# A change to a kernel

A Trainium2 kernel in Tile. Each change is traced through the code before it is run; then its result is given, and at the end why.

## The inputs

From the reference program:

~~~python
kernel_name = 'mk_sandwich_d1_jaxref_r8_e87f48'
~~~

The reference program's inputs, by name, type and shape:

~~~text
L0_attn_hidden_states: float32 [1, 2048, 256]
L0_attn_Wqkv_w: float32 [4096, 256]
L0_attn_Wqkv_b: float32 [4096]
L0_attn_lambda_q1: float32 [128]
L0_attn_lambda_k1: float32 [128]
L0_attn_lambda_q2: float32 [128]
L0_attn_lambda_k2: float32 [128]
L0_attn_subln_w: float32 [256]
L0_attn_out_w: float32 [256, 2048]
L0_attn_out_b: float32 [256]
L0_ffn_SU_ug: float32 [256]
L0_ffn_SU_dp: float32 [1024]
L0_ffn_Wscale_ug: float32 [2048]
L0_ffn_Wscale_dp: float32 [256]
L0_ffn_W_up: float32 [1024, 256]
L0_ffn_W_gate: float32 [1024, 256]
L0_ffn_W_down: float32 [256, 1024]
~~~

## The kernel

This version passes the check below.

~~~python
import math
from contextlib import ExitStack
import concourse.bass as bass
import concourse.tile as tile
from concourse import mybir
from concourse.bass import ts
from concourse.masks import make_causal_mask, make_identity
from concourse._compat import with_exitstack
F32 = mybir.dt.float32
AF = mybir.ActivationFunctionType
ALU = mybir.AluOpType
AX = mybir.AxisListType
PSUM = bass.MemoryType.PSUM
P = 128
S = 2048
HID = 256
H = 16
KV = 8
D = 128
NPAIR = H // 2
NG = KV // 2
INTER = 1024
NT = S // P
NB = S // 512
NFC = INTER // P
NS = S // 256
EPS = 1e-5
LAMBDA_INIT = 0.8 - 0.6 * math.exp(-0.3 * 1)
SCALE = D ** (-0.5)
LAG = 3
MASKED = -1e30
LOWEST = -3e38
C_QKB = 0
C_SUBLN = 24
C_SUUG = 26
C_SUDP = 28
C_WSUG = 36
NCOL = 52
@with_exitstack
def kernel_body(
    ctx: ExitStack,
    tc: tile.TileContext,
    x: bass.AP,
    wqkvT: bass.AP,
    vbias: bass.AP,
    lams: bass.AP,
    outwT: bass.AP,
    outb: bass.AP,
    cols: bass.AP,
    wscale_dp: bass.AP,
    wupT: bass.AP,
    wgateT: bass.AP,
    wdownT: bass.AP,
    had: bass.AP,
    out: bass.AP,
):
    nc = tc.nc
    const = ctx.enter_context(tc.tile_pool(name="const", bufs=1))
    ident = const.tile([P, P], F32, name="ident")
    make_identity(nc, ident)
    mask = const.tile([P, P], F32, name="mask")
    make_causal_mask(nc, mask, MASKED)
    mhalf = const.tile([P, 4], F32, name="mhalf")
    nc.gpsimd.memset(mhalf, -0.5)
    colv = const.tile([P, NCOL], F32, name="colv")
    hadm = const.tile([P, P], F32, name="hadm")
    outb_bc = const.tile([P, HID], F32, name="outb_bc")
    nlam = const.tile([P, 1], F32, name="nlam")
    acc = const.tile([P, NT, HID], F32, name="acc")
    def rstd_of(pool, src, n, tag):
        st = pool.tile([P, 4, 6], F32, tag="st" + tag, name="st" + tag)
        mv = pool.tile([P, 4, 2], F32, tag="mv" + tag, name="mv" + tag)
        for t in range(n):
            nc.vector.bn_stats(st[:, t, :], src[:, t, :])
            nc.vector.bn_aggr(mv[:, t, :], st[:, t, :])
        ve = pool.tile([P, 4], F32, tag="ve" + tag, name="ve" + tag)
        nc.vector.tensor_scalar(ve[:, :n], mv[:, :n, 1], EPS, None, ALU.add)
        rstd = pool.tile([P, 4], F32, tag="rs" + tag, name="rs" + tag)
        nc.gpsimd.tensor_tensor(rstd[:, :n], ve[:, :n], mhalf[:, :n], ALU.pow)
        return mv, rstd
    def normalise(dst, src, mv, rstd, t):
        nc.vector.tensor_scalar(
            dst, src, mv[:, t, 0:1], rstd[:, t : t + 1], ALU.subtract, ALU.mult
        )
    x4 = x.rearrange("(b t p) d -> b p t d", p=P, t=4)
    x2 = x.rearrange("(b t p) d -> b p t d", p=P, t=2)
    outv = out.rearrange("(b t p) d -> b p t d", p=P, t=2)
    with ExitStack() as actx:
        ep = actx.enter_context(tc.tile_pool(name="ep", bufs=3))
        op = actx.enter_context(tc.tile_pool(name="op", bufs=2))
        sm = actx.enter_context(tc.tile_pool(name="sm", bufs=4))
        wop = actx.enter_context(tc.tile_pool(name="wop", bufs=1))
        qkp = actx.enter_context(tc.tile_pool(name="qkp", bufs=1))
        dram = actx.enter_context(tc.tile_pool(name="dram", bufs=4, space=bass.MemoryType.DRAM))
        ps_s = actx.enter_context(tc.tile_pool(name="ps_s", bufs=3, space=PSUM))
        ps_o = actx.enter_context(tc.tile_pool(name="ps_o", bufs=2, space=PSUM))
        actx.enter_context(tc.manual_schedule())
        heads = [qkp.tile([P, S], F32, name=f"h{j}") for j in range(6)]
        qT, kT = heads[:4], heads[4:]
        vt = qkp.tile([P, NT, HID], F32, name="v")
        xstack = ExitStack()
        xtp = xstack.enter_context(tc.tile_pool(name="xtp", bufs=1, side="right"))
        xnT = xtp.tile([P, 2, S], F32, name="xnT")
        wsrc = wqkvT.rearrange("(c p) o -> p c o", p=P)
        loaded = {}
        def load_qkv(g, engine, pieces=1):
            wq = xtp.tile([P, 2, 1024], F32, tag="wq", name=f"wq_{g}")
            vb = xtp.tile([P, 256], F32, tag="vb", name=f"vb_{g}")
            step = 512 // pieces
            for lo in range(0, 512, step):
                engine.dma_start(
                    wq[:, :, lo : lo + step], wsrc[:, :, g * 512 + lo : g * 512 + lo + step]
                )
            for lo, at in ((512, 2048 + g * 256), (768, 3072 + g * 256)):
                engine.dma_start(wq[:, :, lo : lo + 256], wsrc[:, :, at : at + 256])
            nc.gpsimd.dma_start(vb, vbias[:, ts(g, 256)].to_broadcast([P, 256]))
            loaded[g] = wq, vb
        wos = {}
        def load_wo(g):
            wo = wop.tile([P, 2, 2, HID], F32, tag="wo", name=f"wo_{g}")
            nc.gpsimd.dma_start(
                wo.rearrange("p h c o -> p (h c) o"),
                outwT[ts(g, 512), :].rearrange("(k p) o -> p k o", p=P),
            )
            wos[g] = wo
        def scale_wo(g):
            for c in range(2):
                nc.vector.tensor_scalar(
                    wos[g][:, :, c, :],
                    wos[g][:, :, c, :],
                    colv[:, C_SUBLN + c : C_SUBLN + c + 1],
                    1.0 - LAMBDA_INIT,
                    ALU.mult,
                    ALU.mult,
                )
        def project_heads(g, nb, j2, both=True):
            wq, _ = loaded[g]
            cols4 = ts(nb, 512)
            pp = ps_s.tile([P, 1024], F32, tag="sc", name=f"pp_{g}_{nb}_{j2}")
            for h in range(2):
                j = 2 * j2 + h
                for c in range(2):
                    nc.tensor.matmul(
                        pp[:, ts(h, 512)],
                        lhsT=wq[:, c, ts(j, P)],
                        rhs=xnT[:, c, cols4],
                        start=(c == 0),
                        stop=(c == 1),
                    )
            for h in range(2):
                j = 2 * j2 + h
                col = g * 4 + j if j < 4 else H + g * 2 + j - 4
                bias = colv[:, C_QKB + col : C_QKB + col + 1]
                dst = heads[j][:, cols4]
                if h == 0 or not both:
                    nc.scalar.activation(dst, pp[:, ts(h, 512)], AF.Identity, bias=bias)
                else:
                    nc.vector.tensor_scalar(dst, pp[:, ts(h, 512)], bias, None, ALU.add)
        def project_values(g, nb):
            wq, vb = loaded[g]
            pp = ps_s.tile([P, 1024], F32, tag="sc", name=f"pv_{g}_{nb}")
            for t in range(4):
                for c in range(2):
                    nc.tensor.matmul(
                        pp[:, ts(t, 256)],
                        lhsT=xnT[:, c, ts(nb * 4 + t, P)],
                        rhs=wq[:, c, 768:1024],
                        start=(c == 0),
                        stop=(c == 1),
                    )
            nc.vector.tensor_tensor(
                vt[:, ts(nb, 4), :],
                pp.rearrange("p (t e) -> p t e", e=256),
                vb.unsqueeze(1).to_broadcast([P, 4, 256]),
                ALU.add,
            )
        class Unit:
            def __init__(self, g, i, ps):
                self.g, self.i, self.ps = g, i, ps
                self.np = len(ps)
                self.nk = i + 1
                self.L = self.nk * P
                self.ng = self.nk if self.np == 2 else (self.nk + 1) // 2
                self.n = f"{g}_{i}_{ps[0]}"
            def half(self, h):
                return [(h, 0), (h, 1)] if self.np == 2 else [(0, h)]
        def begin(u):
            u.es = [ep.tile([P, S], F32, tag=f"e{m}", name=f"e{m}_{u.n}", bufs=2 + m) for m in range(2)]
            u.mx = sm.tile([P, 4, 2], F32, tag="mx", name=f"mx_{u.n}")
            u.last = sm.tile([P, 4], F32, tag="last", name=f"last_{u.n}")
            u.nb = sm.tile([P, 4], F32, tag="nb", name=f"nb_{u.n}")
            u.d = sm.tile([P, 2, 2], F32, tag="d", name=f"d_{u.n}")
        def scores(u, half):
            for a, m in u.half(half):
                k0 = 2 * a + m
                p = u.ps[a]
                e = u.es[m][:, a * u.L : (a + 1) * u.L]
                nch = (u.L + 1023) // 1024
                best = LOWEST
                for c in range(nch):
                    w = min(1024, u.L - c * 1024)
                    sc = ps_s.tile([P, 1024], F32, tag="sc", name=f"sc_{u.n}_{k0}_{c}")
                    for lo in range(0, w, 512):
                        ww = min(512, w - lo)
                        nc.tensor.matmul(
                            sc[:, lo : lo + ww],
                            lhsT=qT[2 * p + m][:, ts(u.i, P)],
                            rhs=kT[m][:, c * 1024 + lo : c * 1024 + lo + ww],
                            start=True,
                            stop=True,
                        )
                    full = w if c < nch - 1 else w - P
                    if full:
                        nc.vector.tensor_scalar(
                            e[:, c * 1024 : c * 1024 + full],
                            sc[:, :full],
                            1.0,
                            best,
                            ALU.mult,
                            ALU.max,
                            accum_out=u.mx[:, k0, c : c + 1],
                        )
                        best = u.mx[:, k0, c : c + 1]
                    if c == nch - 1:
                        nc.vector.tensor_tensor_reduce(
                            e[:, u.L - P : u.L],
                            sc[:, full : full + P],
                            mask,
                            1.0,
                            best,
                            ALU.add,
                            ALU.max,
                            accum_out=u.last[:, k0 : k0 + 1],
                        )
            lo, hi = (2 * half, 2 * half + 2) if u.np == 2 else (half, half + 1)
            nc.vector.tensor_scalar(u.nb[:, lo:hi], u.last[:, lo:hi], -SCALE, None, ALU.mult)
        def exponentials(u, half):
            for a, m in u.half(half):
                e = u.es[m][:, a * u.L : (a + 1) * u.L]
                nc.scalar.activation(
                    e,
                    e,
                    AF.Exp,
                    bias=u.nb[:, 2 * a + m : 2 * a + m + 1],
                    scale=SCALE,
                    accum_out=u.d[:, a, m : m + 1],
                )
        def pad(u):
            if u.np == 1 and u.nk % 2:
                nc.gpsimd.memset(u.es[0][:, u.L : u.L + P], 0.0)
        def combine(u):
            d1, d2 = u.d[:, : u.np, 0], u.d[:, : u.np, 1]
            r2 = sm.tile([P, 2], F32, tag="r2", name=f"r2_{u.n}")
            nc.vector.reciprocal(r2[:, : u.np], d2)
            cf = sm.tile([P, 2], F32, tag="cf", name=f"cf_{u.n}")
            nc.vector.scalar_tensor_tensor(
                cf[:, : u.np], d1, nlam, r2[:, : u.np], ALU.mult, ALU.mult
            )
            u.ed = sm.tile([P, 2], F32, tag="ed", name=f"ed_{u.n}", bufs=8)
            for a in range(u.np):
                e0, e1 = (u.es[m][:, a * u.L : (a + 1) * u.L] for m in range(2))
                nc.vector.scalar_tensor_tensor(
                    e0, e1, cf[:, a : a + 1], e0, ALU.mult, ALU.add
                )
            turn(u)
            nc.vector.scalar_tensor_tensor(
                u.ed[:, : u.np], d1, EPS, d1, ALU.mult, ALU.mult
            )
        def turn(u):
            e, x = u.es
            ng = u.ng
            xv = x[:, : 256 * ng].rearrange("p (g a c r) -> p r g a c", a=4, g=ng, r=2)
            order = "p (r g a c) -> p r g a c" if u.np == 2 else "p (g r a c) -> p r g a c"
            ev = e[:, : 256 * ng].rearrange(order, g=ng, r=2, a=4)
            for r in range(2):
                nc.vector.transpose(xv[:, r], ev[:, r])
            dr = dram.tile([NT // 2, 4, 32, 4, 64], F32, tag="dr", name=f"dr_{u.n}")
            nc.sync.dma_start(
                dr[:ng].rearrange("g b q a w -> (b q) g (a w)"),
                x[:, : 256 * ng].rearrange("p (g w) -> p g w", g=ng),
            )
            u.pt = ep.tile([P, S], F32, tag="pt", name=f"pt_{u.n}")
            for a in range(4):
                nc.sync.dma_start(
                    u.pt[ts(a, 32), : 256 * ng].rearrange("p (k w) -> p k w", w=64),
                    dr[:ng, :, :, a, :].rearrange("g b q w -> q (g b) w"),
                )
        def values(u):
            po = ps_o.tile([P, 512], F32, tag="o", name=f"po_{u.n}")
            ptv = u.pt[:, : 256 * u.ng].rearrange("p (g q r) -> p g r q", q=P, r=2)
            for a in range(u.np):
                for kc in range(u.nk):
                    g, r = (kc, a) if u.np == 2 else (kc // 2, kc % 2)
                    nc.tensor.matmul(
                        po[:, ts(a, HID)],
                        lhsT=ptv[:, g, r, :],
                        rhs=vt[:, kc, :],
                        start=(kc == 0),
                        stop=(kc == u.i),
                    )
            u.osb = op.tile([P, 512], F32, tag="osb", name=f"osb_{u.n}")
            nc.scalar.copy(u.osb[:, : u.np * HID], po[:, : u.np * HID])
            junk = op.tile([P, HID], F32, tag="junk", name=f"junk_{u.n}", bufs=1)
            u.ss = sm.tile([P, 2], F32, tag="ss", name=f"ss_{u.n}")
            for a in range(u.np):
                nc.scalar.activation(
                    junk, u.osb[:, ts(a, HID)], AF.Square, accum_out=u.ss[:, a : a + 1]
                )
        def inverse(u):
            w = sm.tile([P, 2], F32, tag="u", name=f"u_{u.n}")
            nc.vector.scalar_tensor_tensor(
                w[:, : u.np], u.ss[:, : u.np], 1.0 / 256.0, u.ed[:, : u.np], ALU.mult, ALU.add
            )
            u.f = sm.tile([P, 2], F32, tag="f", name=f"f_{u.n}")
            nc.gpsimd.tensor_tensor(u.f[:, : u.np], w[:, : u.np], mhalf[:, : u.np], ALU.pow)
        def turn_out(u):
            pt = ps_o.tile([P, 512], F32, tag="o", name=f"pot_{u.n}")
            for c in range(2 * u.np):
                nc.tensor.transpose(pt[:, ts(c, P)], u.osb[:, ts(c, P)], ident)
            u.oT = op.tile([P, 512], F32, tag="oT", name=f"oT_{u.n}")
            nc.scalar.copy(u.oT[:, : u.np * HID], pt[:, : u.np * HID])
        def project_out(u):
            u.po = ps_o.tile([P, 512], F32, tag="o", name=f"pout_{u.n}")
            for a in range(u.np):
                for c in range(2):
                    nc.tensor.matmul(
                        u.po[:, ts(a, HID)],
                        lhsT=u.oT[:, ts(2 * a + c, P)],
                        rhs=wos[u.g][:, u.ps[a], c, :],
                        start=(c == 0),
                        stop=(c == 1),
                    )
        def accumulate(u):
            for a in range(u.np):
                before = outb_bc if u.g == 0 and u.ps[a] == 0 else acc[:, u.i, :]
                nc.vector.scalar_tensor_tensor(
                    acc[:, u.i, :], u.po[:, ts(a, HID)], u.f[:, a : a + 1], before, ALU.mult, ALU.add
                )
        pstack = ExitStack()
        xin = pstack.enter_context(tc.tile_pool(name="xin", bufs=3, side="right"))
        xsm = pstack.enter_context(tc.tile_pool(name="xsm", bufs=2, side="right"))
        xts = []
        for b in range(NB):
            xt = xin.tile([P, 4, HID], F32, tag="xt", name=f"xt_{b}")
            nc.sync.dma_start(xt, x4[b])
            xts.append(xt)
        nc.gpsimd.dma_start(colv, cols)
        load_qkv(0, nc.scalar, pieces=2)
        def norm_in(b):
            xt = xts[b]
            mv, rstd = rstd_of(xsm, xt, 4, "x")
            for t in range(4):
                normalise(xt[:, t, :], xt[:, t, :], mv, rstd, t)
        def turn_in(b):
            xt = xts[b]
            pst = ps_s.tile([P, 1024], F32, tag="sc", name=f"pst_{b}").rearrange(
                "p (c q) -> p c q", c=2
            )
            for t in range(4):
                for c in range(2):
                    nc.tensor.transpose(pst[:, c, ts(t, P)], xt[:, t, ts(c, P)], ident)
            nc.scalar.copy(xnT[:, 0, ts(b, 512)], pst[:, 0])
            nc.vector.tensor_copy(xnT[:, 1, ts(b, 512)], pst[:, 1])
        lt = xsm.tile([P, 4, D], F32, tag="lt", name="lt", bufs=1)
        def load_lambdas():
            nc.gpsimd.dma_start(
                lt.rearrange("p k d -> p (k d)"), lams.to_broadcast([P, 4 * D])
            )
            load_wo(0)
            nc.gpsimd.dma_start(outb_bc, outb.to_broadcast([P, HID]))
            nc.gpsimd.dma_start(hadm, had)
        def lambdas():
            ls = xsm.tile([P, 2], F32, tag="ls", name="ls", bufs=1)
            for k in range(2):
                nc.vector.tensor_mul(lt[:, 2 * k, :], lt[:, 2 * k, :], lt[:, 2 * k + 1, :])
            nc.vector.tensor_reduce(
                ls, lt.rearrange("p (k two) d -> p k two d", two=2)[:, :, 0, :], AX.X, ALU.add
            )
            le = xsm.tile([P, 2], F32, tag="le", name="le", bufs=1)
            nc.scalar.activation(le, ls, AF.Exp)
            nc.vector.scalar_tensor_tensor(
                nlam, le[:, 1:2], LAMBDA_INIT, le[:, 0:1], ALU.subtract, ALU.subtract
            )
            scale_wo(0)
        ffn = {}
        def load_ffn():
            xstack.close()
            ffw = actx.enter_context(tc.tile_pool(name="ffw", bufs=1, side="right"))
            ffn["up"] = ffw.tile([P, 2, INTER], F32, name="wup")
            ffn["gate"] = ffw.tile([P, 2, INTER], F32, name="wgate")
            ffn["down"] = ffw.tile([P, NFC, HID], F32, name="wdown")
            nc.gpsimd.dma_start(ffn["up"], wupT.rearrange("(c p) f -> p c f", p=P))
            nc.gpsimd.dma_start(ffn["gate"], wgateT.rearrange("(c p) f -> p c f", p=P))
            nc.gpsimd.dma_start(ffn["down"], wdownT.rearrange("(c p) o -> p c o", p=P))
            ffn["tmp_stack"] = ExitStack()
            ffn["tmp"] = ffn["tmp_stack"].enter_context(
                tc.tile_pool(name="fold", bufs=1, side="right")
            )
            ffn["wsd"] = ffn["tmp"].tile([P, HID], F32, name="wsd")
            nc.gpsimd.dma_start(ffn["wsd"], wscale_dp.to_broadcast([P, HID]))
        def mix_in(which):
            w = ffn[which]
            sd = ffn["tmp"].tile([P, 2, INTER], F32, tag="t0", name=f"sd_{which}")
            nc.vector.tensor_add(sd[:, 0, :], w[:, 0, :], w[:, 1, :])
            nc.vector.tensor_sub(sd[:, 1, :], w[:, 0, :], w[:, 1, :])
            ffn["mixed"] = sd
        def fold_in(which):
            w, sd = ffn[which], ffn["mixed"]
            for c in range(2):
                pf = ps_s.tile([P, 1024], F32, tag="sc", name=f"pf_{which}_{c}")
                for k in range(2):
                    nc.tensor.matmul(
                        pf[:, ts(k, 512)],
                        lhsT=hadm,
                        rhs=sd[:, c, ts(k, 512)],
                        start=True,
                        stop=True,
                    )
                nc.vector.tensor_scalar(
                    w[:, c, :],
                    pf,
                    colv[:, C_SUUG + c : C_SUUG + c + 1],
                    1.0 / 16.0,
                    ALU.mult,
                    ALU.mult,
                )
        def mix_down(n):
            h = 1 << n
            src = ffn["mixed"] if n else ffn["down"]
            bt = ffn["tmp"].tile([P, NFC, HID], F32, tag=f"t{n % 2}", name=f"bt{n}")
            sv = src.rearrange("p (g two h) o -> p g two (h o)", two=2, h=h)
            dv = bt.rearrange("p (g two h) o -> p g two (h o)", two=2, h=h)
            nc.vector.tensor_add(dv[:, :, 0, :], sv[:, :, 0, :], sv[:, :, 1, :])
            nc.vector.tensor_sub(dv[:, :, 1, :], sv[:, :, 0, :], sv[:, :, 1, :])
            ffn["mixed"] = bt
            if n == 2:
                nc.vector.tensor_scalar(ffn["wsd"], ffn["wsd"], 1.0 / 32.0, None, ALU.mult)
        def fold_down(q):
            src = ffn["mixed"]
            pf = ps_s.tile([P, 1024], F32, tag="sc", name=f"pfd_{q}")
            for k in range(2):
                nc.tensor.matmul(
                    pf[:, ts(k, 512)],
                    lhsT=hadm,
                    rhs=src[:, 4 * q + 2 * k : 4 * q + 2 * k + 2, :],
                    start=True,
                    stop=True,
                )
            for k in range(4):
                j = 4 * q + k
                nc.vector.scalar_tensor_tensor(
                    ffn["down"][:, j, :],
                    pf[:, ts(k, HID)],
                    colv[:, C_SUDP + j : C_SUDP + j + 1],
                    ffn["wsd"],
                    ALU.mult,
                    ALU.mult,
                )
        def open_ffn():
            ffn["tmp_stack"].close()
            ffn["p"] = actx.enter_context(tc.tile_pool(name="fp", bufs=3, side="right"))
        def load_x(b):
            ffn["xr", b] = ffn["p"].tile([P, 2, HID], F32, tag="xr", name=f"xr_{b}", bufs=2)
            nc.gpsimd.dma_start(ffn["xr", b], x2[b])
        def front1(b):
            ffn["ln", b] = rstd_of(ffn["p"], acc[:, ts(b, 2), :], 2, "a")
        def front2(b):
            y = acc[:, ts(b, 2), :]
            for t in range(2):
                normalise(y[:, t, :], y[:, t, :], *ffn["ln", b], t)
            nc.vector.tensor_add(y, ffn["xr", b], y)
            ffn["ln", b] = rstd_of(ffn["p"], y, 2, "b")
        def front3(b):
            for t in range(2):
                normalise(ffn["xr", b][:, t, :], acc[:, 2 * b + t, :], *ffn["ln", b], t)
        def turn_ffn(b):
            xr = ffn["xr", b]
            tx = ps_o.tile([P, 512], F32, tag="o", name=f"tx_{b}")
            for c in range(2):
                for t in range(2):
                    nc.tensor.transpose(tx[:, ts(2 * c + t, P)], xr[:, t, ts(c, P)], ident)
            xnT = ffn["p"].tile([P, 2, 256], F32, tag="fxnT", name=f"fxnT_{b}", bufs=2)
            nc.scalar.copy(xnT.rearrange("p c q -> p (c q)"), tx)
            ffn["xnT", b] = xnT
        def hidden(b, k):
            ps = ps_s.tile([P, 1024], F32, tag="sc", name=f"gu_{b}_{k}")
            xnT = ffn["xnT", b]
            for j in range(2):
                fc = 2 * k + j
                for n, which in enumerate(("gate", "up")):
                    for c in range(2):
                        nc.tensor.matmul(
                            ps[:, ts(2 * j + n, 256)],
                            lhsT=ffn[which][:, c, ts(fc, P)],
                            rhs=xnT[:, c, :],
                            start=(c == 0),
                            stop=(c == 1),
                        )
            for j in range(2):
                fc = 2 * k + j
                pg, pu = ps[:, ts(2 * j, 256)], ps[:, ts(2 * j + 1, 256)]
                wsu = colv[:, C_WSUG + fc : C_WSUG + fc + 1]
                wsg = colv[:, C_WSUG + NFC + fc : C_WSUG + NFC + fc + 1]
                hT = ffn["p"].tile([P, 256], F32, tag="hT", name=f"hT_{b}_{fc}", bufs=11)
                nc.scalar.activation(hT, pg, AF.Sigmoid, scale=wsg)
                nc.vector.scalar_tensor_tensor(hT, pg, wsg, hT, ALU.mult, ALU.mult)
                nc.vector.scalar_tensor_tensor(hT, pu, wsu, hT, ALU.mult, ALU.mult)
                ffn["hT", b, fc] = hT
        def back(b):
            pd = ps_o.tile([P, 2, HID], F32, tag="o", name=f"pd_{b}")
            for t in range(2):
                for fc in range(NFC):
                    nc.tensor.matmul(
                        pd[:, t, :],
                        lhsT=ffn["hT", b, fc][:, ts(t, P)],
                        rhs=ffn["down"][:, fc, :],
                        start=(fc == 0),
                        stop=(fc == NFC - 1),
                    )
            ffn["pd", b] = pd
        def finish1(b, lo=0, n=2):
            ffn["ln", b, lo] = rstd_of(ffn["p"], ffn["pd", b][:, lo : lo + n, :], n, "c")
        def finish2(b, lo=0, n=2):
            tag, bufs = ("xr", 2) if lo else ("y", 1)
            z = ffn["p"].tile([P, 2, HID], F32, tag=tag, name=f"y_{b}_{lo}", bufs=bufs)[:, :n, :]
            for t in range(n):
                normalise(z[:, t, :], ffn["pd", b][:, lo + t, :], *ffn["ln", b, lo], t)
            nc.vector.tensor_add(z, z, acc[:, 2 * b + lo : 2 * b + lo + n, :])
            nc.sync.dma_start(outv[b][:, lo : lo + n, :], z)
        def ffn_pieces():
            for b in range(NS - 1, -1, -1):
                prev, nxt = b + 1 < NS, b > 0
                if nxt:
                    load_x(b - 1)
                yield hidden(b, 0)
                if nxt:
                    front2(b - 1)
                if prev:
                    yield back(b + 1)
                    finish1(b + 1)
                yield hidden(b, 1)
                if nxt:
                    front3(b - 1)
                if prev:
                    finish2(b + 1)
                yield hidden(b, 2)
                if nxt:
                    turn_ffn(b - 1)
                    if b > 1:
                        front1(b - 2)
                yield hidden(b, 3)
            back(0)
            for lo in range(2):
                finish1(0, lo, 1)
                finish2(0, lo, 1)
        pieces = ffn_pieces()
        def ffn_piece():
            next(pieces, None)
        units = []
        for g in range(NG):
            short = [Unit(g, i, (0, 1)) for i in range(NT // 2)]
            long = [Unit(g, i, (p,)) for i in range(NT // 2, NT) for p in range(2)]
            if g == 0:
                units += short + long
            else:
                units += [
                    Unit(g, i, (p,)) for i in range(NT - 1, NT // 2 - 1, -1) for p in range(2)
                ] + short[::-1]
        place = {(u.g, u.i, u.ps[0]): k for k, u in enumerate(units)}
        before, mid, between, after = {}, {}, {}, {}
        def put(where, step, f, *args, **kw):
            where.setdefault(step, []).append(lambda: f(*args, **kw))
        def put_block(where, steps, g, nb, parts, both=True):
            for step, part in zip(steps, parts):
                if part == 3:
                    put(where, step, project_values, g, nb)
                else:
                    put(where, step, project_heads, g, nb, part, both=both)
        put(before, 0, norm_in, 0)
        put(before, 0, load_lambdas)
        put(before, 0, turn_in, 0)
        put_block(before, [0] * 2, 0, 0, [2, 0], both=False)
        put(before, 0, norm_in, 1)
        put(before, 0, turn_in, 1)
        put_block(before, [0] * 2, 0, 0, [1, 3], both=False)
        put(before, 0, norm_in, 2)
        put_block(mid, [0] * 2, 0, 1, [0, 1], both=False)
        put(between, 0, turn_in, 2)
        put_block(between, [0] * 2, 0, 1, [2, 3], both=False)
        put(between, 0, lambdas)
        put(mid, 1, norm_in, 3)
        put_block(mid, [1] * 2, 0, 2, [0, 1], both=False)
        put_block(between, [1, 1], 0, 2, [2, 3], both=False)
        put(mid, 2, turn_in, 3)
        put_block(between, [2, 3, 3, 4], 0, 3, range(4), both=False)
        put(after, 4, pstack.close)
        for g in range(1, NG):
            end = place[g, NT - 1, 0]
            put(after, end - 12, load_qkv, g, nc.sync)
            put(after, end + LAG, load_wo, g)
            put(mid, end + LAG + 1, scale_wo, g)
            if g == 1:
                for nb in range(3):
                    put_block(between, [end + 5 - 2 * nb, end + 6 - 2 * nb], g, nb, [0, 1])
                put_block(before, [end] * 2, g, 3, [0, 1])
                for nb in range(4):
                    put_block(before, [end], g, nb, [2])
                    put_block(after, [end + 2], g, nb, [3])
            else:
                put_block(between, [end - 5, end - 4, end - 4, end - 3], g, 3, range(4))
                put_block(between, [end - 3, end - 3, end - 2, end - 2], g, 2, range(4))
                put_block(between, [end - 2, end - 1, end - 1], g, 1, range(3))
                put_block(after, [end - 1, end], g, 1, [3])
                put_block(before, [end], g, 0, [2])
                put_block(between, [end, end + 1], g, 0, [0, 1])
                put_block(after, [end + 2], g, 0, [3])
        last = len(units)
        first = place[NG - 1, NT - 1, 0]
        put(after, first + 3, load_ffn)
        put(after, first + 5, mix_in, "up")
        put(after, first + 6, fold_in, "up")
        put(after, first + 6, mix_in, "gate")
        put(after, first + 7, fold_in, "gate")
        for n in range(3):
            put(after, first + 8 + n, mix_down, n)
        put(after, first + 11, fold_down, 0)
        put(after, first + 12, fold_down, 1)
        put(after, first + 12, open_ffn)
        put(after, first + 12, load_x, NS - 1)
        for j, part in enumerate((front1, front2, front3)):
            put(after, first + 14 + j, part, NS - 1)
        put(after, first + 16, front1, NS - 2)
        put(before, last - 5, turn_ffn, NS - 1)
        for where, step, count in (
            *((w, last - 4 + j, 1) for j in range(4) for w in (between, after)),
            *((w, last + j, 1) for j in range(LAG + 1) for w in (before, between)),
            (after, last + LAG + 1, 6 * NS),
        ):
            for _ in range(count):
                put(where, step, ffn_piece)
        at = lambda k: units[k] if 0 <= k < len(units) else None
        for step in range(len(units) + LAG + 2):
            for f in before.get(step, ()):
                f()
            new, mixed = at(step), at(step - 1)
            ripe, out1, out2 = at(step - LAG), at(step - LAG - 1), at(step - LAG - 2)
            if new:
                begin(new)
                scores(new, 0)
                exponentials(new, 0)
            if out1:
                inverse(out1)
            if out2:
                accumulate(out2)
            if mixed:
                combine(mixed)
            for f in mid.get(step, ()):
                f()
            if new:
                pad(new)
                scores(new, 1)
            if out1:
                turn_out(out1)
            for f in between.get(step, ()):
                f()
            if ripe:
                values(ripe)
            if new:
                exponentials(new, 1)
            if out1:
                project_out(out1)
            for f in after.get(step, ()):
                f()
def _hadamard(n):
    import numpy as np
    h = np.ones((1, 1), np.float32)
    while len(h) < n:
        h = np.block([[h, h], [h, -h]])
    return np.ascontiguousarray(h, dtype=np.float32)
def kernel(**inputs):
    import numpy as np
    import concourse.bacc as bacc
    from concourse.bass_utils import run_bass_kernel_spmd
    a = {k: np.asarray(v) for k, v in inputs.items()}
    at, ff = "L0_attn_", "L0_ffn_"
    def columns(v):
        return v.reshape(-1, P).T
    def row(*vs):
        return np.ascontiguousarray(np.concatenate([v.reshape(1, -1) for v in vs], axis=1))
    xin = a[at + "hidden_states"]
    qkvb = a[at + "Wqkv_b"]
    nqk = (H + KV) * D
    arrays = {
        "x": xin.reshape(S, HID),
        "wqkvT": a[at + "Wqkv_w"].T,
        "vbias": row(qkvb[nqk:]),
        "lams": row(*(a[at + "lambda_" + n] for n in ("q1", "k1", "q2", "k2"))),
        "outwT": a[at + "out_w"].T,
        "outb": row(a[at + "out_b"]),
        "cols": np.concatenate(
            [
                columns(v)
                for v in (
                    qkvb[:nqk],
                    a[at + "subln_w"],
                    a[ff + "SU_ug"],
                    a[ff + "SU_dp"],
                    a[ff + "Wscale_ug"],
                )
            ],
            axis=1,
        ),
        "wscale_dp": row(a[ff + "Wscale_dp"]),
        "wupT": a[ff + "W_up"].T,
        "wgateT": a[ff + "W_gate"].T,
        "wdownT": a[ff + "W_down"].T,
        "had": _hadamard(P),
    }
    nc = bacc.Bacc("TRN2", target_bir_lowering=False, num_devices=1)
    feeds, args = {}, []
    for name, v in arrays.items():
        v = np.ascontiguousarray(v)
        feeds[f"in_{name}"] = v
        args.append(
            nc.dram_tensor(f"in_{name}", v.shape, mybir.dt.from_np(v.dtype), kind="ExternalInput").ap()
        )
    args.append(nc.dram_tensor("out_0", (S, HID), F32, kind="ExternalOutput").ap())
    with tile.TileContext(nc) as tc:
        kernel_body(tc, *args)
    r = run_bass_kernel_spmd(nc, [feeds], core_ids=[0])
    return r.results[0]["out_0"].reshape(xin.shape)
~~~

## The check

Each version is built for the chip and then run in the instruction-level simulator with its race detector on. The run must end, and the outputs must be finite and agree with the reference within bounds. A version can fail by a data race, a semaphore race, a deadlock, NaN or inf, wrong values, a read of memory that it has not written, or a refusal by the build. The simulator fills memory that was never written with NaN and refuses most reads of bytes that still belong to an earlier tile. Tile gives a tile its slot at its first write; tiles of one tag take their slots in the order in which the code first writes them, while other ready work may be reordered; a deadlock over slots is found when the kernel is built.

## Change 1, to the kernel above

~~~diff
--- before.py
+++ after.py
@@ -62,6 +62,8 @@
     make_causal_mask(nc, mask, MASKED)
     mhalf = const.tile([P, 4], F32, name="mhalf")
     nc.gpsimd.memset(mhalf, -0.5)
+    ones = const.tile([P, 1], F32, name="ones")
+    nc.gpsimd.memset(ones, 1.0)
     colv = const.tile([P, NCOL], F32, name="colv")
     hadm = const.tile([P, P], F32, name="hadm")
     outb_bc = const.tile([P, HID], F32, name="outb_bc")
@@ -286,46 +288,51 @@
                     dr[:ng, :, :, a, :].rearrange("g b q w -> q (g b) w"),
                 )
         def values(u):
-            po = ps_o.tile([P, 512], F32, tag="o", name=f"po_{u.n}")
-            ptv = u.pt[:, : 256 * u.ng].rearrange("p (g q r) -> p g r q", q=P, r=2)
-            for a in range(u.np):
+            u.po = ps_o.tile([P, 512], F32, tag="o", name=f"po_{u.n}")
+            po = u.po[:, : u.np * HID].rearrange("e (c q) -> e c q", c=2)
+            ptv = u.pt[:, : 256 * u.ng].rearrange("p (g w) -> p g w", w=256)
+            for c in range(2):
                 for kc in range(u.nk):
-                    g, r = (kc, a) if u.np == 2 else (kc // 2, kc % 2)
+                    if u.np == 2:
+                        rhs = ptv[:, kc, :]
+                    else:
+                        rhs = ptv[:, kc // 2, :].rearrange("p (q r) -> p r q", r=2)[:, kc % 2, :]
                     nc.tensor.matmul(
-                        po[:, ts(a, HID)],
-                        lhsT=ptv[:, g, r, :],
-                        rhs=vt[:, kc, :],
+                        po[:, c, :],
+                        lhsT=vt[:, kc, ts(c, P)],
+                        rhs=rhs,
                         start=(kc == 0),
                         stop=(kc == u.i),
                     )
-            u.osb = op.tile([P, 512], F32, tag="osb", name=f"osb_{u.n}")
-            nc.scalar.copy(u.osb[:, : u.np * HID], po[:, : u.np * HID])
-            junk = op.tile([P, HID], F32, tag="junk", name=f"junk_{u.n}", bufs=1)
-            u.ss = sm.tile([P, 2], F32, tag="ss", name=f"ss_{u.n}")
+            u.oT = op.tile([P, 2, 2, P], F32, tag="oT", name=f"oT_{u.n}")
+            sq = op.tile([P, 2, 2, P], F32, tag="sq", name=f"sq_{u.n}", bufs=1)
+            u.sq = op.tile([P, 2, P], F32, tag="s2", name=f"s2_{u.n}")
+            pov = po.rearrange("e c (q a) -> e c a q", a=u.np)
+            for c in range(2):
+                nc.scalar.copy(u.oT[:, c, : u.np, :], pov[:, c])
+                nc.scalar.activation(sq[:, c, : u.np, :], pov[:, c], AF.Square)
+            nc.gpsimd.tensor_tensor(
+                u.sq[:, : u.np, :], sq[:, 0, : u.np, :], sq[:, 1, : u.np, :], ALU.add
+            )
+        def sum_squares(u):
             for a in range(u.np):
-                nc.scalar.activation(
-                    junk, u.osb[:, ts(a, HID)], AF.Square, accum_out=u.ss[:, a : a + 1]
+                nc.tensor.matmul(
+                    u.po[:, a : a + 1], lhsT=u.sq[:, a, :], rhs=ones, start=True, stop=True
                 )
         def inverse(u):
             w = sm.tile([P, 2], F32, tag="u", name=f"u_{u.n}")
             nc.vector.scalar_tensor_tensor(
-                w[:, : u.np], u.ss[:, : u.np], 1.0 / 256.0, u.ed[:, : u.np], ALU.mult, ALU.add
+                w[:, : u.np], u.po[:, : u.np], 1.0 / 256.0, u.ed[:, : u.np], ALU.mult, ALU.add
             )
             u.f = sm.tile([P, 2], F32, tag="f", name=f"f_{u.n}")
             nc.gpsimd.tensor_tensor(u.f[:, : u.np], w[:, : u.np], mhalf[:, : u.np], ALU.pow)
-        def turn_out(u):
-            pt = ps_o.tile([P, 512], F32, tag="o", name=f"pot_{u.n}")
-            for c in range(2 * u.np):
-                nc.tensor.transpose(pt[:, ts(c, P)], u.osb[:, ts(c, P)], ident)
-            u.oT = op.tile([P, 512], F32, tag="oT", name=f"oT_{u.n}")
-            nc.scalar.copy(u.oT[:, : u.np * HID], pt[:, : u.np * HID])
         def project_out(u):
-            u.po = ps_o.tile([P, 512], F32, tag="o", name=f"pout_{u.n}")
+            u.pout = ps_o.tile([P, 512], F32, tag="o", name=f"pout_{u.n}")
             for a in range(u.np):
                 for c in range(2):
                     nc.tensor.matmul(
-                        u.po[:, ts(a, HID)],
-                        lhsT=u.oT[:, ts(2 * a + c, P)],
+                        u.pout[:, ts(a, HID)],
+                        lhsT=u.oT[:, c, a, :],
                         rhs=wos[u.g][:, u.ps[a], c, :],
                         start=(c == 0),
                         stop=(c == 1),
@@ -334,7 +341,7 @@
             for a in range(u.np):
                 before = outb_bc if u.g == 0 and u.ps[a] == 0 else acc[:, u.i, :]
                 nc.vector.scalar_tensor_tensor(
-                    acc[:, u.i, :], u.po[:, ts(a, HID)], u.f[:, a : a + 1], before, ALU.mult, ALU.add
+                    acc[:, u.i, :], u.pout[:, ts(a, HID)], u.f[:, a : a + 1], before, ALU.mult, ALU.add
                 )
         pstack = ExitStack()
         xin = pstack.enter_context(tc.tile_pool(name="xin", bufs=3, side="right"))
@@ -475,7 +482,7 @@
                 normalise(ffn["xr", b][:, t, :], acc[:, 2 * b + t, :], *ffn["ln", b], t)
         def turn_ffn(b):
             xr = ffn["xr", b]
-            tx = ps_o.tile([P, 512], F32, tag="o", name=f"tx_{b}")
+            tx = ps_s.tile([P, 1024], F32, tag="sc", name=f"tx_{b}")[:, :512]
             for c in range(2):
                 for t in range(2):
                     nc.tensor.transpose(tx[:, ts(2 * c + t, P)], xr[:, t, ts(c, P)], ident)
@@ -507,7 +514,7 @@
                 nc.vector.scalar_tensor_tensor(hT, pu, wsu, hT, ALU.mult, ALU.mult)
                 ffn["hT", b, fc] = hT
         def back(b):
-            pd = ps_o.tile([P, 2, HID], F32, tag="o", name=f"pd_{b}")
+            pd = ps_s.tile([P, 2, 512], F32, tag="sc", name=f"pd_{b}")[:, :, :HID]
             for t in range(2):
                 for fc in range(NFC):
                     nc.tensor.matmul(
@@ -538,11 +545,10 @@
                 if prev:
                     yield back(b + 1)
                     finish1(b + 1)
+                    finish2(b + 1)
                 yield hidden(b, 1)
                 if nxt:
                     front3(b - 1)
-                if prev:
-                    finish2(b + 1)
                 yield hidden(b, 2)
                 if nxt:
                     turn_ffn(b - 1)
@@ -649,26 +655,26 @@
                 scores(new, 0)
                 exponentials(new, 0)
             if out1:
-                inverse(out1)
+                sum_squares(out1)
             if out2:
                 accumulate(out2)
             if mixed:
                 combine(mixed)
+            if out1:
+                inverse(out1)
             for f in mid.get(step, ()):
                 f()
             if new:
                 pad(new)
                 scores(new, 1)
-            if out1:
-                turn_out(out1)
             for f in between.get(step, ()):
                 f()
+            if out1:
+                project_out(out1)
             if ripe:
                 values(ripe)
             if new:
                 exponentials(new, 1)
-            if out1:
-                project_out(out1)
             for f in after.get(step, ()):
                 f()
 def _hadamard(n):
~~~

### Trace

1. Hunks in order.
   - `ones` [P,1] joins `const`, with a Pool memset.
   - `values` swaps operands: `lhsT=vt`, `rhs=ptv`, output in `u.po` split by c. Tags `osb` and `junk` go; `sq` (bufs=1) and `s2` arrive; `oT` becomes [P,2,2,P].
   - `sum_squares` writes columns 0..np-1 of `u.po`; `inverse` reads them; `turn_out` goes.
   - `project_out` and `accumulate` use `u.pout`.
   - `tx` and `pd` move from tag `o` (2 slots, one bank each) to `sc` (3 slots, two banks each).
   - `finish2(b+1)` moves directly behind `finish1(b+1)`.
   - In a step, `sum_squares` goes before `accumulate`, `inverse` after `combine`, and `project_out` before `values`.

2. Shapes in `values`, pair unit. `pt` holds per g 256 columns in (q r) order, where the old view took r = a. The new `rhs=ptv[:, kc, :]` streams all 256, so `po[:, c, :]` gets column 2q+a. The view `"e c (q a) -> e c a q"` undoes exactly that. The contraction is over k partitions in both `vt` and `pt`, and the output partition is e within half c. For c=0 the output is columns 0..255, for c=1 256..511: one 2 KiB bank, N=256.

3. Single unit, i=8, nk=9. kc=0 takes g=0,r=0; kc=1 takes g=0,r=1; kc=8 takes g=4,r=0, and `u.ng`=5, so the slice exists. N=128, with outputs at 0..127 and 128..255. `pov[:, c]` is [P,1,128] and matches `oT[:, c, :1, :]`. The c=0 group finishes (`stop=(kc == u.i)`) before c=1's start clears the bank's written bits, so no open partial sum is lost.

4. Projection. `lhsT=u.oT[:, c, a, :]` is [e,q] for half c of pair a, against `wos[...][:, u.ps[a], c, :]`, whose partition is e of the same c. This is the old transposed value without the transpose. `oT` has its writer in `values` at step s-1, before the read at step s.

5. Sum of squares. ScalarE may read PSUM; `sq[:, c]` is written for both c. Pool adds two SBUF operands into `u.sq`, so Pool touches no PSUM. The matmul contracts e with `ones`, giving [q,1]: the sum over all 256 features once both halves were added. For a=1 the second `start=True` clears bits but not data, as the Trainium skill's PSUM text states, so column 0 survives. Nothing accumulates there afterwards.

6. Does column 0 of `u.po` get overwritten before it was read? The ScalarE copies and squares come in `values` one step earlier, and the matmul needs `u.sq`, which itself depends on those squares. The remaining accesses in the bank are on different engines (PE, ACT, DVE). The Trainium skill warns that two engines on one bank and quadrant collide even at disjoint columns. All these accesses are to one tracked tile, where same-bank pairs of two engines are serialized: c=0's copy cannot run under c=1's matmuls.

7. `inverse` on VectorE: `u.po[:, : u.np]` is its only PSUM tensor, while `u.ed` and `w` are SBUF. Two PSUM inputs would be the hazard, and there is just one. `u.ed` has bufs=8 and was written at that unit's `combine`, three steps earlier.

8. Tag `o`, steady state. Step s-1 writes pout(s-5), then po(s-4). Step s: `accumulate` finishes pout(s-5), `inverse` finishes po(s-4), then `project_out` takes the first slot and `values` the second. Each reused slot has all its readers earlier in the code. The first ripe step takes a slot only for po; the step after the last ripe one only for pout. No more than two tiles are live.

9. Other slots. `oT` and `s2` (2 each) are read in the step following their write; `sq` is freed by the Pool add. Bytes per partition: before 4+4+1 KiB, now 4+2+2 KiB, plus a tiny `ones`. PSUM remains 6+2 banks.

10. `wos`: at step end+4 `scale_wo` is in mid, ahead of `project_out` for the first unit of the new group. At end+3, `project_out` of unit end-1 precedes `load_wo` in after. The move before `values` crosses neither line.

11. `pd` in tag `sc`: [P,2,512] puts t=0 and t=1 in separate banks, each output 256 wide. Does it outlive other `sc` tiles? `yield back(b + 1)` suspends before `finish1`. Pieces 1..8 fill steps last-4..last-1, two each. Pieces 1–4 are `hidden(7,0..3)`, piece 5 `hidden(6,0)`, piece 6 `back(7)`, in after of step last-2. Piece 7, with `finish1(7)` and `finish2(7)`, is in between of step last-1. In that step the unit (i=0, two pairs) writes two `sc` tiles in `scores(new, 0)` and two in `scores(new, 1)`, all before piece 7.

12. So four tiles pass while pd_7 holds one of three slots. Call them A, B, C, D. If slots strictly rotated, C would want pd_7's slot. Its release lies in `finish2(7)` on VectorE behind the reduce that reads C, and that would be a cycle. But slots come from a free pool at first write: A is released after its `tensor_tensor_reduce`, which precedes C in the code, and C can take it; D takes B's. A's read needs only PE and the mask. With the free pool there is no cycle; two free slots suffice.

13. Later `back` calls: pieces 9..16 run at steps last..last+3, where `new` is None. `back(6)` is piece 11 and `back(5)` piece 16; no score tile falls between either and its finish. At the tail `back(0)` is followed directly by both finishes. `tx` is consumed by the ScalarE copy at once.

14. `finish2` moved earlier: `ffn["ln", b, lo]` is set by `finish1` immediately before, and the `acc` rows were completed in `front2` earlier. `y` (bufs=1) waits for its preceding output DMA. The move shortens the hold on `pd`.

15. Weighing. Layout, sums, written bits and tag `o` all close. The riskiest new access is pd_7 held across four score tiles; it closes on allocation from the free pool at first write, with the reduces on A and B coming before C and D. If allocation rotated, a build-time deadlock would result. The forecast is a pass, with that deadlock as the main remaining risk.

Verdict before the run: it passes the check (chance of passing: 77 in 100).

### Result

The version passed the check.

## Why change 1 passed

A near version deadlocked:

~~~text
DeadlockException: Deadlock detected!
Tile tx_7_8396 (needed by I-8397, InstMatmult from kernel.py::488) is waiting for a slot of tag 'o' of pool 'ps_o' (bufs=2); all of that tag's slots are held by po_3_8_1_8367, pout_3_8_0_8364.
If the tiles on a line above must be live at the same time, raise bufs= for their tag or give some of them another tag.
  line 735, in kernel: with tile.TileContext(nc) as tc:
~~~

From that version to this one:

~~~diff
--- before.py
+++ after.py
@@ -483,5 +483,5 @@
         def turn_ffn(b):
             xr = ffn["xr", b]
-            tx = ps_o.tile([P, 512], F32, tag="o", name=f"tx_{b}")
+            tx = ps_s.tile([P, 1024], F32, tag="sc", name=f"tx_{b}")[:, :512]
             for c in range(2):
                 for t in range(2):
@@ -515,5 +515,5 @@
                 ffn["hT", b, fc] = hT
         def back(b):
-            pd = ps_o.tile([P, 2, HID], F32, tag="o", name=f"pd_{b}")
+            pd = ps_s.tile([P, 2, 512], F32, tag="sc", name=f"pd_{b}")[:, :, :HID]
             for t in range(2):
                 for fc in range(NFC):
@@ -546,9 +546,8 @@
                     yield back(b + 1)
                     finish1(b + 1)
+                    finish2(b + 1)
                 yield hidden(b, 1)
                 if nxt:
                     front3(b - 1)
-                if prev:
-                    finish2(b + 1)
                 yield hidden(b, 2)
                 if nxt:
~~~

The easiest place to break is tag `o`, which has two slots. `po` used to be released by reads inside `values`. Now `u.po` is also written by `sum_squares` and read by `inverse`, both one step later, while `pout` waits for `accumulate`. So between steps both slots are held.

The near version shows the cost. `turn_ffn` for b=7 is put in `before` at step last-5. There `out1` is unit (3,8,1) and `out2` is (3,8,0), exactly the message's holders, `po_3_8_1` and `pout_3_8_0`. Their releasing reads come later in that step. Likely the cycle closes because `sum_squares` and the score matmuls stand behind tx on TensorE, while `accumulate` follows the score reduces on VectorE.

In this version `tx = ps_s.tile([P, 1024], F32, tag="sc", ...)` takes tag `o` out of that request, and its readers follow at once. `back` likewise leaves `o`. Its `pd_7` then spans four score tiles, but the other two `sc` slots serve them, and `finish2` directly behind `finish1` frees `pd` before `hidden(6,1)`. What `pd` alone would do in `o` is not run. The deciding rule, two slots for a tag with a slot kept until its last reader, comes from the message and the code.

On a chip. No chip run of this version is shown, and a pass in the simulator leaves that open.

The trace in hindsight. The forecast was right. Step 8 decided tag `o` (pout and po, never a third once tx and pd leave), and steps 11 to 13 decided tag `sc`. Step 8's step offsets, the four score tiles and pieces 5 to 16 recount correctly.

Step 12 has one false statement: "A's read needs only PE and the mask". That `tensor_tensor_reduce` also writes `e` and `u.last`, so it needs their slots; the e0 slot comes free after an earlier unit's `turn`, so the conclusion stands.

The pass settles step 12's doubt: strict rotation would have given C pd_7's slot and closed a cycle. That step rested on slots coming from a free pool. The trace did not show why tx had to leave `o`, which the near version supplies.

To carry over. When a change makes a PSUM tile live into the next step, list the holders of its tag at every point where another routine first writes a tile of that tag, and check that, where the holders fill all of the tag's slots, at least one holder's last read comes before that point in the code.
